# A change to a kernel

A Trainium2 kernel in Tile for eight cores. Each change is traced through the code before it is run; then its result is given, and at the end why.

## The inputs

From the reference program:

~~~python
kernel_name = 'mk_seq_preln_d1_jaxref_r8_4b14d4'
_drawn_inputs = setup_float32
def setup_float32(seed: int=0):
    np.random.seed(seed)
    _w = jnp.asarray
    def _L0_attn_setup():
        import jax, jax.numpy as jnp
        import numpy as np
        HEADS = 16
        def _fm(t):
            return jax.nn.elu(t) + 1.0
        key = jax.random.key(0)
        ks = jax.random.split(key, 9)
        B, N, D = (4, 1024, 128)
        s = 1.0 / np.sqrt(D)
        return {'x': jax.random.normal(ks[0], (B, N, D), dtype=jnp.float32), 'wq': jax.random.normal(ks[1], (D, D), dtype=jnp.float32) * s, 'bq': jnp.zeros((D,), dtype=jnp.float32), 'wk': jax.random.normal(ks[2], (D, D), dtype=jnp.float32) * s, 'bk': jnp.zeros((D,), dtype=jnp.float32), 'wv': jax.random.normal(ks[3], (D, D), dtype=jnp.float32) * s, 'bv': jnp.zeros((D,), dtype=jnp.float32), 'wo': jax.random.normal(ks[4], (D, D), dtype=jnp.float32) * s, 'bo': jnp.zeros((D,), dtype=jnp.float32)}
    _L0_attn_in = _L0_attn_setup()
    def _L0_ffn_setup():
        import jax, jax.numpy as jnp
        import numpy as np
        B, S, D, E, F = (2, 256, 128, 8, 512)
        key = jax.random.key(0)
        ks = jax.random.split(key, 4)
        return {'hidden_states': jax.random.normal(ks[0], (B, S, D), dtype=jnp.float32), 'Wr': jax.random.normal(ks[1], (D, E), dtype=jnp.float32) * (1.0 / np.sqrt(D)), 'W1': jax.random.normal(ks[2], (E, D, F), dtype=jnp.float32) * (1.0 / np.sqrt(D)), 'b1': jnp.zeros((E, F), dtype=jnp.float32), 'W2': jax.random.normal(ks[3], (E, F, D), dtype=jnp.float32) * (1.0 / np.sqrt(F)), 'b2': jnp.zeros((E, D), dtype=jnp.float32)}
    _L0_ffn_in = _L0_ffn_setup()
    _d = {'L0_attn_x': _L0_attn_in['x'], 'L0_attn_wq': _L0_attn_in['wq'], 'L0_attn_bq': _L0_attn_in['bq'], 'L0_attn_wk': _L0_attn_in['wk'], 'L0_attn_bk': _L0_attn_in['bk'], 'L0_attn_wv': _L0_attn_in['wv'], 'L0_attn_bv': _L0_attn_in['bv'], 'L0_attn_wo': _L0_attn_in['wo'], 'L0_attn_bo': _L0_attn_in['bo'], 'L0_ffn_Wr': _L0_ffn_in['Wr'], 'L0_ffn_W1': _L0_ffn_in['W1'], 'L0_ffn_b1': _L0_ffn_in['b1'], 'L0_ffn_W2': _L0_ffn_in['W2'], 'L0_ffn_b2': _L0_ffn_in['b2']}
    _x0 = _d['L0_attn_x']
    _d['L0_attn_x'] = jax.random.normal(jax.random.fold_in(jax.random.key(0), 1), (4, 512, 128), dtype=_x0.dtype)
    del _x0
    return _d
def setup_float32(seed=0):
    import zlib
    import numpy as np
    out = dict(_drawn_inputs(seed))
    spreads = {'L0_attn_bq': (0.0, 2.0),
     'L0_attn_bk': (0.0, 2.0),
     'L0_attn_bv': (0.0, 0.1),
     'L0_attn_bo': (0.0, 0.1),
     'L0_ffn_b1': (0.0, 0.314),
     'L0_ffn_b2': (0.0, 0.1)}
    factors = {}
    for name, (base, spread) in spreads.items():
        noise = np.random.default_rng([zlib.crc32(name.encode()), seed]).standard_normal(out[name].shape)
        drawn = base * np.exp(spread * noise) if base else spread * noise
        out[name] = jnp.asarray(drawn.astype(out[name].dtype))
    for name, factor in factors.items():
        out[name] = (out[name] * factor).astype(out[name].dtype)
    return out
def setup_inputs():
    return {k: jnp.asarray(v).astype(jnp.bfloat16) for k, v in setup_float32(0).items()}
~~~

## The kernel

This version passes the check below.

~~~python
from concourse import bass, libnrt, mybir
F32 = mybir.dt.float32
BF = mybir.dt.bfloat16
U32 = mybir.dt.uint32
I32 = mybir.dt.int32
ACT = mybir.ActivationFunctionType
ALU = mybir.AluOpType
AX = mybir.AxisListType
ENG = mybir.EngineType
CAP = 64
EPS_HI = 134 * 2.0**-27
CAP8_BITS = 0x44000000
def input_shard_spec():
    return {"L0_attn_x": (("core_a", "core_b"), None, None)}
def kernel(tc, ins, outs):
    nc = tc.nc
    out = outs[0]
    W = {k.replace("L0_attn_", "").replace("L0_ffn_", ""): v[tuple(slice(None) for _ in v.shape)] for k, v in ins.items()}
    V, S, T, G, Y = nc.vector, nc.scalar, nc.tensor, nc.gpsimd, nc.sync
    with tc.sbuf_pool(name="sb", bufs=1) as sb, tc.psum_pool(name="ps", bufs=1) as ps:
        def st(shape, dt=BF, name=None):
            return sb.tile(shape, dt, name=name, tag=name)
        def bank(b, shape, name, dt=F32):
            return ps.tile(shape, dt, name=name, tag=f"b{b}")
        with tc.manual_schedule(engines={ENG.PE, ENG.Activation, ENG.DVE, ENG.Pool, ENG.SP}):
            body(tc, nc, W, V, S, T, G, Y, st, bank, out)
def body(tc, nc, W, V, S, T, G, Y, st, bank, out):
    xa = st([128, 4, 128], name="xa")
    wkvq = st([128, 384], name="wkvq")
    wr = st([128, 8], name="wr")
    wo = st([128, 128], name="wo")
    bo = st([128, 1], name="bo")
    w1 = st([128, 8, 512], name="w1")
    w2 = st([128, 8, 512], name="w2")
    bkq = st([128, 256], name="bkq")
    b1 = st([128, 512], name="b1")
    b2 = st([128, 128], name="b2")
    row = st([128, 2, 8], name="row")
    vb1 = st([128, 256], name="vb1")
    Y.dma_start(out=xa[:], in_=W["x"][0].rearrange("(p j) d -> p j d", j=4))
    S.dma_start(out=wkvq[:, 0:128], in_=W["wk"])
    ones = st([128, 128], name="ones")
    eights = st([128, 128], name="eights")
    V.memset(ones[:], 1.0)
    V.memset(bkq[:], 0.0)
    V.memset(bkq[0:2, :], 1.0)
    V.memset(b1[:], 0.0)
    V.memset(b2[:], 0.0)
    ones4 = ones[:].unsqueeze(1).broadcast_to([128, 4, 128])
    Y.dma_start(out=bkq[0:1, 0:128], in_=W["bk"].unsqueeze(0))
    S.dma_start(out=wkvq[:, 256:384], in_=W["wq"])
    S.preload_act_table_set("natural_log_exp_and_others")
    Y.dma_start(out=bkq[0:1, 128:256], in_=W["bq"].unsqueeze(0))
    Y.dma_start(out=wo[:], in_=W["wo"])
    Y.dma_start(out=wr[:], in_=W["Wr"])
    Y.dma_start(out=wkvq[:, 128:256], in_=W["wv"])
    Y.dma_start(out=b1[0:8, :], in_=W["b1"])
    Y.dma_start(out=b2[0:8, :], in_=W["b2"])
    Y.dma_start(out=w1[:], in_=W["W1"].rearrange("e d f -> d e f"))
    Y.dma_start(out=w2[:], in_=W["W2"].rearrange("e (p c) d -> p e (c d)", c=4))
    epsc = st([128, 1], F32, name="epsc")
    neg1 = st([128, 1], F32, name="neg1")
    V.memset(epsc[:], 1e-5)
    V.memset(neg1[:], -1.0)
    CW = st([128, 272], name="CW")
    C, ident = CW[:, 0:128], CW[:, 128:256]
    G.affine_select(ident, ones[:], [[-1, 128]], ALU.is_equal, 0.0, base=0, channel_multiplier=1)
    G.dma_start(out=vb1[:, 0:128], in_=W["bv"].unsqueeze(0).broadcast_to([128, 128]))
    G.dma_start(out=bo[:], in_=W["bo"].unsqueeze(1))
    hpl = G.partition_id() % 2
    G.memset(vb1[:, 128:256], 1.0)
    bm = st([128, 128], name="bm")
    bmt = st([128, 128], name="bmt")
    G.affine_select(bmt[:].rearrange("p (a b) -> p a b", b=8), ones[:].rearrange("p (a b) -> p a b", b=8),
                    [[-8, 16], [0, 8]], ALU.is_ge, 0.0, base=0, channel_multiplier=1)
    G.affine_select(bm[:].rearrange("p (a b) -> p a b", b=8), bmt[:].rearrange("p (a b) -> p a b", b=8),
                    [[8, 16], [0, 8]], ALU.is_ge, 0.0, base=7, channel_multiplier=-1)
    every = [st([128, 8, 128], name=f"every{t}") for t in range(2)]
    V.tensor_scalar(C, ident, 1.0 / 128, None, ALU.subtract)
    V.memset(eights[:], 8.0)
    epsr = st([128, 128], name="epsr")
    V.memset(epsr[:], 0.0)
    V.memset(epsr[0:2, :], 1e-6 - EPS_HI)
    V.memset(epsr[0:1, :], EPS_HI)
    def spin(b, n, k=4):
        warm = bank(b, [128, 512], f"warm{nc.next_id()}")
        for _ in range(n):
            T.matmul(warm[:, 0:128 * k], ones[:], ones4[:, 0:k, :], start=True, stop=True)
    pT = [bank((1, 5)[g], [128, 2, 128], f"pT{g}", BF) for g in range(2)]
    pcwk = bank(0, [128, 128], "pcwk")
    pbk = bank(2, [128, 128], "pbk")
    pcwv = bank(6, [128, 256], "pcwv")
    wc = st([128, 384], name="wc")
    bk1 = st([128, 128], F32, name="bk1")
    stt = st([128, 4, 6], F32, name="stt")
    mv = st([128, 4, 2], F32, name="mv")
    lnv = st([128, 4], F32, name="lnv")
    rs = st([128, 4], F32, name="rs")
    rso = st([128, 2], name="rso")
    xT = st([128, 4, 128], name="xT")
    xs = st([128, 4, 128], name="xs")
    xoT = st([128, 2, 128], name="xoT")
    u1 = st([128, 4, 128], F32, name="u1")
    ek = st([128, 4, 128], name="ek")
    kf = st([128, 4, 128], name="kf")
    spin(7, 4, 4)
    spin(7, 1, 2)
    for j in range(2):
        T.transpose(pT[0][:, j, :], xa[:, j, :], ident)
    T.matmul(pcwk[:], C, wkvq[:, 0:128], start=True, stop=True)
    for j in range(2):
        T.transpose(pT[1][:, j, :], xa[:, 2 + j, :], ident)
    T.matmul(pbk[:], ones[:], bkq[:, 0:128], start=True, stop=True)
    spin(7, 1, 2)
    for j in range(4):
        V.bn_stats(stt[:, j, :], xa[:, j, :])
    for j in range(4):
        V.bn_aggr(mv[:, j, :], stt[:, j, :])
    V.tensor_copy(xT[:, 2:4, :], pT[1][:])
    S.copy(xT[:, 0:2, :], pT[0][:])
    S.copy(wc[:, 0:128], pcwk[:])
    S.copy(bk1[:], pbk[:])
    S.activation(lnv[:], mv[:, :, 1], ACT.Ln, bias=epsc[:], scale=1.0)
    S.activation(rs[:], lnv[:], ACT.Exp, scale=-0.5)
    pkk = [bank((3, 4)[g], [128, 2, 128], f"pkk{g}") for g in range(2)]
    for i in range(2):
        T.matmul(pkk[0][:, i, :], xT[:, i, :], wc[:, 0:128], start=True, stop=True)
    for i in range(2):
        T.matmul(pkk[1][:, i, :], xT[:, 2 + i, :], wc[:, 0:128], start=True, stop=True)
    T.matmul(pcwv[:, 128:256], C, wkvq[:, 256:384], start=True, stop=True)
    spin(7, 1, 4)
    G.tensor_copy(xoT[:], xT[:, bass.ds(hpl, 2, step=2), :])
    G.tensor_copy(rso[:], rs[:, bass.ds(hpl, 2, step=2)])
    def k_in(j):
        V.scalar_tensor_tensor(u1[:, j, :], pkk[j // 2][:, j % 2, :], rs[:, j:j + 1], bk1[:], ALU.mult, ALU.add)
    def k_exp(g):
        S.activation(ek[:, 2 * g:2 * g + 2, :], u1[:, 2 * g:2 * g + 2, :], ACT.Exp, bias=neg1[:], scale=1.0)
    def k_out(E, g):
        sl = slice(2 * g, 2 * g + 2)
        E.scalar_tensor_tensor(kf[:, sl, :], ek[:, sl, :], 1.0, u1[:, sl, :], ALU.min, ALU.max)
    def x_norm(j):
        G.tensor_scalar(xs[:, j, :], xa[:, j, :], rs[:, j:j + 1], None, ALU.mult)
    for j in range(4):
        k_in(j)
    for j in range(2, 4):
        x_norm(j)
    for j in range(2):
        S.activation(xs[:, j, :], xa[:, j, :], ACT.Copy, scale=rs[:, j:j + 1])
    k_exp(0)
    S.copy(wc[:, 256:384], pcwv[:, 128:256])
    k_exp(1)
    prs = bank(1, [128, 2, 128], "prs")
    pwT = bank(0, [128, 128], "pwT", BF)
    woT = st([128, 128], name="woT")
    pset = bank(2, [128, 8], "pset")
    xnT = st([128, 2, 128], name="xnT")
    pq = bank(5, [128, 2, 128], "pq")
    eq_ = st([128, 2, 128], name="eq_")
    qT = st([128, 2, 128], name="qT")
    WO = st([128, 264], name="WO")
    for t in range(2):
        T.matmul(prs[:, t, :], rso[:, t:t + 1].broadcast_to([128, 128]), ident, start=True, stop=True)
    T.matmul(pq[:], bkq[:, 128:256], ones4[:, 0:2, :], start=True, stop=False)
    T.matmul(pset[:], C, wr[:], start=True, stop=True)
    T.transpose(pwT[:], wo[:], ident)
    V.tensor_tensor(xnT[:], xoT[:], prs[:], ALU.mult)
    spin(7, 1, 4)
    T.matmul(pq[:], wc[:, 256:384], xnT[:], start=False, stop=True)
    T.matmul(pcwv[:, 0:128], C, wkvq[:, 128:256], start=True, stop=True)
    spin(7, 1, 1)
    k_out(V, 0)
    S.activation(eq_[:], pq[:], ACT.Exp, bias=neg1[:], scale=1.0)
    k_out(V, 1)
    V.tensor_copy(CW[:, 256:264], pset[:])
    V.tensor_tensor(CW[:, 264:272], pset[:], CW[:, 256:264], ALU.subtract)
    S.copy(woT[:], pwT[:])
    S.copy(wc[:, 128:256], pcwv[:, 0:128])
    V.scalar_tensor_tensor(qT[:], eq_[:], 1.0, pq[:], ALU.min, ALU.max)
    G.tensor_copy(WO[:, 128:256], wo[:])
    G.memset(row[:], 0.0)
    G.iota(row[0:1], [[0, 2], [1, 8]], base=-256, channel_multiplier=0, allow_small_or_imprecise_dtypes=True)
    io8 = st([128, 2, 8], U32, name="io8")
    G.iota(io8[:], [[0, 2], [1, 8]], base=0, channel_multiplier=0)
    up = st([128, 128], name="up")
    G.affine_select(up[:], eights[:], [[1, 128]], ALU.is_gt, 0.0, base=0, channel_multiplier=-1)
    ohs = st([128, 8, CAP], name="ohs")
    G.affine_select(ohs[:], ones[:, 0:CAP].unsqueeze(1).broadcast_to([128, 8, CAP]), [[1, 8], [0, CAP]], ALU.is_equal, 0.0,
                    base=0, channel_multiplier=-1)
    iosl = st([128, 8, CAP], name="iosl")
    G.iota(iosl[:], [[1, 8], [8, CAP]], base=-256, channel_multiplier=0, allow_small_or_imprecise_dtypes=True)
    iocol = st([128, 4], F32, name="iocol")
    G.iota(iocol[0:CAP, :], [[2, 4]], base=-256, channel_multiplier=8, allow_small_or_imprecise_dtypes=True)
    G.iota(iocol[CAP:128, :], [[2, 4]], base=-255, channel_multiplier=8, allow_small_or_imprecise_dtypes=True)
    pM = bank(7, [128, 128], "pM")
    pk0 = bank(4, [128, 128], "pk0")
    pk1 = bank(3, [128, 128], "pk1")
    MT = st([128, 128], name="MT")
    BD = st([128, 2, 128], name="BD")
    pset2 = bank(2, [128, 136], "pset2")
    for j in range(2):
        T.matmul(pM[:], xs[:, j, :], kf[:, j, :], start=(j == 0), stop=False)
    for i in range(2):
        T.matmul(pk1[:], kf[:, i, :], vb1[:, 128:256], start=(i == 0), stop=False)
    for i in range(2):
        T.matmul(pk0[:], kf[:, i, :], vb1[:, 0:128], start=(i == 0), stop=False)
    for j in range(2, 4):
        T.matmul(pM[:], xs[:, j, :], kf[:, j, :], start=False, stop=(j == 3))
    for i in range(2, 4):
        T.matmul(pk1[:], kf[:, i, :], vb1[:, 128:256], start=False, stop=(i == 3))
    for i in range(2, 4):
        T.matmul(pk0[:], kf[:, i, :], vb1[:, 0:128], start=False, stop=False)
    T.matmul(pset2[:, 0:128], woT[:], CW[:, 0:128], start=True, stop=True)
    T.matmul(pset2[:, 128:136], woT[:], CW[:, 256:264], start=True, stop=False)
    T.matmul(pset2[:, 128:136], woT[:], CW[:, 264:272], start=False, stop=True)
    pden = bank(5, [128, 2, 128], "pden")
    T.matmul(pden[:], epsr[:], ones4[:, 0:2, :], start=True, stop=False, skip_group_check=True)
    S.copy(MT[:], pM[:])
    S.copy(WO[:, 0:128], pset2[:, 0:128])
    S.copy(WO[:, 256:264], pset2[:, 128:136])
    V.tensor_tensor(BD[:, 1, :], pk1[:], bm[:], ALU.mult)
    T.matmul(pk0[:], MT[:], wc[:, 128:256], start=False, stop=True)
    V.tensor_tensor(BD[:, 0, :], pk0[:], bm[:], ALU.mult)
    p2 = [bank((0, 3)[t], [128, 256], f"p2{t}") for t in range(2)]
    plv = bank(6, [128, 8], "plv")
    plc = bank(7, [128, 8 + 16], "plc")
    pl = [plv[:, 0:8], plc[:, 0:8]]
    pcm = plc[:, 8:24]
    lz = st([128, 2, 128], F32, name="lz")
    zz = st([128, 2, 128], F32, name="zz")
    sc = st([128, 2, 128], name="sc")
    bob = bo[:].broadcast_to([128, 128])
    pnum = bank(1, [128, 2, 128], "pnum")
    for t in range(2):
        T.matmul(pden[:, t, :], BD[:, 1, :], qT[:, t, :], start=False, stop=True, skip_group_check=True)
    for t in range(2):
        T.matmul(pnum[:, t, :], BD[:, 0, :], qT[:, t, :], start=True, stop=True)
    for t in range(2):
        S.activation(lz[:, t, :], pden[:, t, :], ACT.Ln)
    for t in range(2):
        S.activation(zz[:, t, :], lz[:, t, :], ACT.Exp, scale=-1.0)
    for t in range(2):
        T.matmul(p2[t][:], xoT[:, t, :], CW[:, 0:256], start=True, stop=False, skip_group_check=True)
    for t in range(2):
        T.matmul(pl[t], xoT[:, t, :], CW[:, 256:264], start=True, stop=False, skip_group_check=True)
        T.matmul(pl[t], xoT[:, t, :], CW[:, 264:272], start=False, stop=False, skip_group_check=True)
    for t in range(2):
        T.matmul(p2[t][:], bob, CW[:, 0:256], start=False, stop=False, skip_group_check=True)
        T.matmul(pl[t], bob, CW[:, 256:264], start=False, stop=False, skip_group_check=True)
        T.matmul(pl[t], bob, CW[:, 264:272], start=False, stop=False, skip_group_check=True)
    T.matmul(pcm[:, 0:16], ones[:], row[:].rearrange("p a b -> p (a b)"), start=False, stop=False, skip_group_check=True)
    for t in range(2):
        V.tensor_tensor(sc[:, t, :], pnum[:, t, :], zz[:, t, :], ALU.mult)
    for t in range(2):
        T.matmul(pl[t], sc[:, t, :], WO[:, 256:264], start=False, stop=True, skip_group_check=True)
        T.matmul(p2[t][:], sc[:, t, :], WO[:, 0:256], start=False, stop=True, skip_group_check=True)
    sq = st([128, 2, 128], name="sq")
    ssq = st([128, 2], F32, name="ssq")
    ln2 = st([128, 2], F32, name="ln2")
    cm = st([128, 1], F32, name="cm")
    rn2 = st([128, 2], F32, name="rn2")
    hr = st([128, 2], F32, name="hr")
    l8 = st([128, 2, 8], F32, name="l8")
    ix = st([128, 2, 8], U32, name="ix")
    eqn = st([128, 2, 8], name="eqn")
    dl = st([128, 2, 8], F32, name="dl")
    vj = st([128, 2, 8], F32, name="vj")
    v = st([128, 2], F32, name="v")
    vb = st([128, 2], name="vb")
    xn2 = st([128, 2, 128], name="xn2")
    x2s = st([128, 2, 128], F32, name="x2s")
    P = [st([128, 2, 4, CAP], name=f"P{q}") for q in range(2)]
    PT = st([128, 4, 2, 128], name="PT")
    def hidden_bias(i, dst):
        for k in range(2):
            c = 2 * (i % 2) + k
            T.matmul(dst[:, k], b1[:, c::4], ohs[:, 4 * (i // 2):4 * (i // 2) + 4, :], start=(k == 0), stop=False, skip_group_check=True)
    pre = []
    def hidden_bank(b):
        pre.append(bank(b, [128, 2, 4, CAP], f"pre{b}"))
        hidden_bias(len(pre) - 1, pre[-1])
    hidden_bank(4)
    hidden_bank(2)
    for t in range(2):
        S.activation(sq[:, t, :], p2[t][:, 0:128], ACT.Square, accum_out=ssq[:, t:t + 1])
    for t in range(2):
        V.max(l8[:, t, :], pl[t])
    for t in range(2):
        V.max_index(ix[:, t, :], l8[:, t, :], pl[t])
    V.tensor_tensor(eqn[:], io8[:], ix[:, :, 0:1].broadcast_to([128, 2, 8]), ALU.is_equal)
    V.tensor_tensor(dl[:], l8[:], l8[:, :, 0:1].broadcast_to([128, 2, 8]), ALU.subtract)
    T.matmul(pcm[:, 0:8], up[:], eqn[:, 0, :], start=False, stop=True, skip_group_check=True)
    T.matmul(pcm[:, 8:16], up[:], eqn[:, 1, :], start=False, stop=False, skip_group_check=True)
    T.matmul(pcm[:, 8:16], eights[:], eqn[:, 0, :], start=False, stop=True, skip_group_check=True)
    ptot = bank(1, [128, 8], "ptot")
    for t in range(2):
        T.matmul(ptot[:], eights[:], eqn[:, t, :], start=(t == 0), stop=(t == 1))
    S.activation(ln2[:], ssq[:], ACT.Ln, bias=epsc[:], scale=1.0 / 128)
    S.activation(rn2[:], ln2[:], ACT.Exp, scale=-0.5)
    for t in range(2):
        S.activation(xn2[:, t, :], p2[t][:, 0:128], ACT.Copy, scale=rn2[:, t:t + 1])
    for t in range(2):
        V.scalar_tensor_tensor(vj[:, t, :], pcm[:, 8 * t:8 * t + 8], 1.0, eqn[:, t, :], ALU.mult, ALU.mult, accum_out=v[:, t:t + 1])
    S.preload_act_table_set("gelu_and_others")
    def dispatch(codes):
        for q in range(2):
            for t in range(2):
                V.tensor_scalar(P[q][:, t], iosl[:, 4 * q:4 * q + 4, :], codes[:, t:t + 1], None, ALU.is_equal)
    V.tensor_reduce(cm[:], ptot[:], AX.X, ALU.max)
    dispatch(v)
    G.tensor_copy(vb[:], v[:])
    def hidden(i, dst, src):
        for k in range(2):
            c = 2 * (i % 2) + k
            for j in range(4):
                e = 4 * (i // 2) + j
                T.matmul(dst[:, k, j, :], w1[:, e, c::4], src[:, e, :], start=False, stop=True, skip_group_check=True)
    def slot_bias(dst, g0, firsts):
        for k in range(len(dst)):
            g = g0 + k
            T.matmul(dst[k], ohs[:, 2 * g:2 * g + 2, :].rearrange("p a b -> p (a b)"), b2[:],
                     start=(k in firsts), stop=False, skip_group_check=True)
    def project(q, dst, src, c, js=range(4)):
        for j in js:
            e = 4 * q + j
            T.matmul(dst[e // 2][CAP * (e % 2):CAP * (e % 2) + CAP, :], src[:, c, j, :], w2[:, e, 128 * c:128 * c + 128],
                     start=False, stop=(c == 3), skip_group_check=True)
    hidden_bank(6)
    hidden_bank(7)
    pg = [bank((5, 1)[q], [128, 4, CAP], f"pg{q}") for q in range(2)]
    xe = st([128, 8, CAP], name="xe")
    for q in range(2):
        for t in range(2):
            T.matmul(pg[q][:], xn2[:, t, :], P[q][:, t], start=(t == 0), stop=(t == 1))
    ALLE = (ENG.PE, ENG.Activation, ENG.DVE, ENG.Pool, ENG.SP)
    regs = nc.alloc_registers("over", engines=ALLE)
    reg = {r.engine: r for r in regs}
    def load_most(e):
        nc.reg_load(reg[e], cm[0:1, 0:1].bitcast(I32))
    load_most(ENG.Pool)
    load_most(ENG.SP)
    V.tensor_copy(xe[:, 0:4, :], pg[0][:])
    V.tensor_copy(xe[:, 4:8, :], pg[1][:])
    V.tensor_scalar(hr[:], rn2[:], 0.5, None, ALU.mult)
    V.tensor_tensor(dl[:], dl[:], hr[:].unsqueeze(2).broadcast_to([128, 2, 8]), ALU.mult)
    th = st([128, 2, 8], F32, name="th")
    es = st([128, 2], F32, name="es")
    ta = st([128, 2, 8], F32, name="ta")
    tb = st([128, 2, 8], F32, name="tb")
    pmx = st([128, 2], F32, name="pmx")
    vr = st([128, 2, 128], name="vr")
    for t in range(2):
        G.memset(every[t][:], 0.0)
    h = [st([128, 4, 4, CAP], name=f"h{q}") for q in range(2)]
    osb = st([128, 4, 128], name="osb")
    pvr = bank(5, [128, 2, 128], "pvr")
    poA = bank(1, [128, 2, 128], "poA")
    for i in range(4):
        hidden(i, pre[i], xe)
        if i == 0:
            for t in range(2):
                T.matmul(pvr[:, t, :], vb[:, t:t + 1].broadcast_to([128, 128]), ident, start=True, stop=True)
            V.tensor_copy(vr[:], pvr[:])
        if i == 1:
            S.activation(th[:], dl[:], ACT.Tanh)
        if i == 2:
            load_most(ENG.Activation)
        if i < 3:
            S.activation(h[i // 2][:, 2 * (i % 2):2 * (i % 2) + 2], pre[i][:], ACT.Gelu)
    for m in range(2):
        S.activation(h[1][:, 2:4, 2 * m:2 * m + 2], pre[3][:, :, 2 * m:2 * m + 2], ACT.Gelu)
    poB = [bank((5, 4)[g], [128, 128], f"poB{g}") for g in range(2)]
    po = [poA[:, 0, :], poA[:, 1, :], poB[0][:], poB[1][:]]
    slot_bias(po[0:2], 0, (0,))
    slot_bias(po[2:4], 2, (0, 1))
    load_most(ENG.PE)
    for c in range(4):
        project(0, po, h[0], c)
    def match(g, dst, codes):
        V.tensor_scalar(dst[:, g], codes[:], iocol[:, g:g + 1], None, ALU.is_equal)
    V.tensor_scalar(ta[:], th[:], -1.0, 1.0, ALU.mult, ALU.add)
    match(0, PT, vr)
    V.reciprocal(ta[:], ta[:])
    match(1, PT, vr)
    load_most(ENG.DVE)
    V.scalar_tensor_tensor(tb[:], th[:], 1.0, ta[:], ALU.add, ALU.mult)
    V.tensor_reduce(es[:], tb[:], AX.X, ALU.add)
    match(2, PT, vr)
    V.reciprocal(pmx[:], es[:])
    match(3, PT, vr)
    V.tensor_copy(osb[:, 0:2, :], poA[:])
    y = st([128, 2, 128], name="y")
    yp = [bank((2, 7)[t], [128, 128], f"yp{t}") for t in range(2)]
    def combine(g):
        for t in range(2):
            T.matmul(yp[t][:], PT[:, g, t, :], osb[:, g, :], start=(g == 0), stop=(g == 3))
    for c in range(2):
        project(1, po, h[1], c)
    for m in range(2):
        for c in (2, 3):
            project(1, po, h[1], c, (2 * m, 2 * m + 1))
    V.tensor_copy(osb[:, 2, :], po[2])
    for t in range(2):
        S.copy(x2s[:, t, :], p2[t][:, 128:256])
    S.copy(osb[:, 3, :], po[3])
    combine(0)
    combine(1)
    combine(2)
    combine(3)
    vq = st([128, 2], F32, name="vq")
    vlo = st([128, 2], F32, name="vlo")
    vqb = st([128, 2], name="vqb")
    left = st([1, 1], I32, name="left")
    def more():
        V.tensor_scalar(vq[:], vq[:], -8.0 * CAP, None, ALU.add)
        V.tensor_scalar(vlo[:], vq[:], -256.0, -2048.0, ALU.is_lt, ALU.mult)
        V.tensor_tensor(vqb[:], vq[:], vlo[:], ALU.add)
        dispatch(vq)
        xe2 = st([128, 8, CAP], name="xe2")
        pg2 = bank(0, [128, 8, CAP], "pg2")
        for q in range(2):
            for t in range(2):
                T.matmul(pg2[:, 4 * q:4 * q + 4, :], xn2[:, t, :], P[q][:, t], start=(t == 0), stop=(t == 1))
        V.tensor_copy(xe2[:], pg2[:])
        h2 = [st([128, 4, 4, CAP], name=f"h2{q}") for q in range(2)]
        for i in range(4):
            pr = bank((3, 6)[i % 2], [128, 2, 4, CAP], f"pr{i}")
            hidden_bias(i, pr)
            hidden(i, pr, xe2)
            S.activation(h2[i // 2][:, 2 * (i % 2):2 * (i % 2) + 2], pr[:], ACT.Gelu)
        PT2 = st([128, 4, 2, 128], name="PT2")
        vr2 = st([128, 2, 128], name="vr2")
        pv2 = bank(0, [128, 2, 128], "pv2")
        for t in range(2):
            T.matmul(pv2[:, t, :], vqb[:, t:t + 1].broadcast_to([128, 128]), ident, start=True, stop=True)
        V.tensor_copy(vr2[:], pv2[:])
        for g in range(4):
            match(g, PT2, vr2)
        po2 = bank(3, [128, 4, 128], "po2")
        pos = [po2[:, g, :] for g in range(4)]
        slot_bias(pos, 0, (0,))
        for q in range(2):
            for c in range(4):
                project(q, pos, h2[q], c)
        osb2 = st([128, 4, 128], name="osb2")
        V.tensor_copy(osb2[:], po2[:])
        yp2 = bank(0, [128, 2, 128], "yp2")
        for t in range(2):
            for g in range(4):
                T.matmul(yp2[:, t, :], PT2[:, g, t, :], osb2[:, g, :], start=(g == 0), stop=(g == 3))
        for t in range(2):
            V.scalar_tensor_tensor(x2s[:, t, :], yp2[:, t, :], pmx[:, t:t + 1], x2s[:, t, :], ALU.mult, ALU.add)
    fv = nc.snap(regs, min_val=0, max_val=2**31 - 1)
    with tc.If(fv > CAP8_BITS):
        V.tensor_copy(left[:], cm[0:1, :])
        V.tensor_copy(vq[:], v[:])
        lv = nc.values_load(left[0:1, 0:1], min_val=1, max_val=8 * 256)
        with tc.For_i(1, (lv + (8 * CAP - 1)) // (8 * CAP), 1):
            more()
    for t in range(2):
        V.scalar_tensor_tensor(y[:, t, :], yp[t][:], pmx[:, t:t + 1], x2s[:, t, :], ALU.mult, ALU.add)
    with tc.collective(replica_groups=[list(range(8))], shared_outs=[every[0][:], every[1][:]], sems=2) as cc:
        for arm in tc.SwitchCoreId([ENG.Pool]):
            r = arm.logical % 8
            root = libnrt.PhysicalAddress.from_phys(
                libnrt.logical_to_physical_core_id(arm.logical - r, arm.node_id_4), node_id=arm.node_id_4)
            mask = libnrt.get_dma_mask_from_physical(arm.pa.phys, root.phys)
            for t in range(2):
                cc.remote_dma(every[t][:, r, :], y[:, t, :], remote_sem=cc.sems[t], pid=root.pnc,
                              routing_id=root.rid, dma_engine_mask=mask)
            if r == 0:
                for t in range(2):
                    cc.wait_inc(cc.sems[t], 96, acquire=[every[t][:]])
    for t in range(2):
        Y.dma_start(out=out.rearrange("b (p t h) d -> t p b (h d)", h=2, t=2)[t],
                    in_=every[t][:].rearrange("p (b h) d -> p b (h d)", h=2))
~~~

## The check

Each version is built for the chip and then run in the instruction-level simulator with its race detector on. The run must end, and the outputs must be finite and agree with the reference within bounds. A version can fail by a data race, a semaphore race, a deadlock, NaN or inf, wrong values, a read of memory that it has not written, or a refusal by the build. The simulator fills memory that was never written with NaN and refuses most reads of bytes that still belong to an earlier tile. Tile gives a tile its slot at its first write; tiles of one tag take their slots in the order in which the code first writes them, while other ready work may be reordered; a deadlock over slots is found when the kernel is built. The race detector takes semaphore waits and drains, with what follows from them, as order. Queue order serves between TensorE's matmuls and transposes, except in the row-tile case below; on another engine it does not order a compute instruction's write after an earlier compute instruction's read, whatever the distance. It also counts as data races, when nothing orders them, two engines on one PSUM bank and 32-partition quadrant, reads included; two matmuls from different row tiles of one tiling mode into one bank and quadrant; and two Pool instructions in which different Q7 cores both read or both write the same 16 partitions, the cores being counted from each operand's start partition. A wait on an engine's compute instruction covers its earlier compute instructions. Most reads of SBUF or PSUM bytes last written under another tensor's name are refused, padding included.

## Change 1, to the kernel above

~~~diff
--- before.py
+++ after.py
@@ -268,15 +268,14 @@
     vb = st([128, 2], name="vb")
     xn2 = st([128, 2, 128], name="xn2")
     x2s = st([128, 2, 128], F32, name="x2s")
-    P = [st([128, 2, 4, CAP], name=f"P{q}") for q in range(2)]
+    P = [st([128, 2, 2, CAP], name=f"P{g}") for g in range(4)]
     PT = st([128, 4, 2, 128], name="PT")
-    def hidden_bias(i, dst):
-        for k in range(2):
-            c = 2 * (i % 2) + k
-            T.matmul(dst[:, k], b1[:, c::4], ohs[:, 4 * (i // 2):4 * (i // 2) + 4, :], start=(k == 0), stop=False, skip_group_check=True)
+    def hidden_bias(g, dst):
+        for c in range(4):
+            T.matmul(dst[:, c], b1[:, c::4], ohs[:, 2 * g:2 * g + 2, :], start=(c == 0), stop=False, skip_group_check=True)
     pre = []
     def hidden_bank(b):
-        pre.append(bank(b, [128, 2, 4, CAP], f"pre{b}"))
+        pre.append(bank(b, [128, 4, 2, CAP], f"pre{b}"))
         hidden_bias(len(pre) - 1, pre[-1])
     hidden_bank(4)
     hidden_bank(2)
@@ -301,36 +300,38 @@
     for t in range(2):
         V.scalar_tensor_tensor(vj[:, t, :], pcm[:, 8 * t:8 * t + 8], 1.0, eqn[:, t, :], ALU.mult, ALU.mult, accum_out=v[:, t:t + 1])
     S.preload_act_table_set("gelu_and_others")
-    def dispatch(codes):
-        for q in range(2):
-            for t in range(2):
-                V.tensor_scalar(P[q][:, t], iosl[:, 4 * q:4 * q + 4, :], codes[:, t:t + 1], None, ALU.is_equal)
+    def place(g, t, codes):
+        V.tensor_scalar(P[g][:, t], iosl[:, 2 * g:2 * g + 2, :], codes[:, t:t + 1], None, ALU.is_equal)
     V.tensor_reduce(cm[:], ptot[:], AX.X, ALU.max)
-    dispatch(v)
+    for g in range(2):
+        for t in range(2):
+            place(g, t, v)
+    place(2, 0, v)
     G.tensor_copy(vb[:], v[:])
-    def hidden(i, dst, src):
-        for k in range(2):
-            c = 2 * (i % 2) + k
-            for j in range(4):
-                e = 4 * (i // 2) + j
-                T.matmul(dst[:, k, j, :], w1[:, e, c::4], src[:, e, :], start=False, stop=True, skip_group_check=True)
-    def slot_bias(dst, g0, firsts):
-        for k in range(len(dst)):
-            g = g0 + k
-            T.matmul(dst[k], ohs[:, 2 * g:2 * g + 2, :].rearrange("p a b -> p (a b)"), b2[:],
-                     start=(k in firsts), stop=False, skip_group_check=True)
-    def project(q, dst, src, c, js=range(4)):
-        for j in js:
-            e = 4 * q + j
-            T.matmul(dst[e // 2][CAP * (e % 2):CAP * (e % 2) + CAP, :], src[:, c, j, :], w2[:, e, 128 * c:128 * c + 128],
-                     start=False, stop=(c == 3), skip_group_check=True)
+    def hidden(g, dst, src):
+        for c in range(4):
+            for j in range(2):
+                T.matmul(dst[:, c, j, :], w1[:, 2 * g + j, c::4], src[:, 2 * g + j, :], start=False, stop=True, skip_group_check=True)
+    def slot_bias(dst, g, first):
+        T.matmul(dst, ohs[:, 2 * g:2 * g + 2, :].rearrange("p a b -> p (a b)"), b2[:],
+                 start=first, stop=False, skip_group_check=True)
+    def project(g, dst, src, cs=range(4)):
+        for c in cs:
+            for j in range(2):
+                T.matmul(dst[CAP * j:CAP * j + CAP, :], src[:, c, j, :], w2[:, 2 * g + j, 128 * c:128 * c + 128],
+                         start=False, stop=(c == 3), skip_group_check=True)
     hidden_bank(6)
     hidden_bank(7)
     pg = [bank((5, 1)[q], [128, 4, CAP], f"pg{q}") for q in range(2)]
     xe = st([128, 8, CAP], name="xe")
-    for q in range(2):
-        for t in range(2):
-            T.matmul(pg[q][:], xn2[:, t, :], P[q][:, t], start=(t == 0), stop=(t == 1))
+    def gather(g):
+        dst = pg[g // 2][:, 2 * (g % 2):2 * (g % 2) + 2, :]
+        for t in range(2):
+            T.matmul(dst, xn2[:, t, :], P[g][:, t], start=(g % 2 == 0 and t == 0), stop=(t == 1), skip_group_check=True)
+    def gathered(g):
+        V.tensor_copy(xe[:, 2 * g:2 * g + 2, :], pg[g // 2][:, 2 * (g % 2):2 * (g % 2) + 2, :])
+    gather(0)
+    gather(1)
     ALLE = (ENG.PE, ENG.Activation, ENG.DVE, ENG.Pool, ENG.SP)
     regs = nc.alloc_registers("over", engines=ALLE)
     reg = {r.engine: r for r in regs}
@@ -338,10 +339,11 @@
         nc.reg_load(reg[e], cm[0:1, 0:1].bitcast(I32))
     load_most(ENG.Pool)
     load_most(ENG.SP)
-    V.tensor_copy(xe[:, 0:4, :], pg[0][:])
-    V.tensor_copy(xe[:, 4:8, :], pg[1][:])
-    V.tensor_scalar(hr[:], rn2[:], 0.5, None, ALU.mult)
-    V.tensor_tensor(dl[:], dl[:], hr[:].unsqueeze(2).broadcast_to([128, 2, 8]), ALU.mult)
+    gathered(0)
+    gathered(1)
+    place(2, 1, v)
+    for t in range(2):
+        place(3, t, v)
     th = st([128, 2, 8], F32, name="th")
     es = st([128, 2], F32, name="es")
     ta = st([128, 2, 8], F32, name="ta")
@@ -350,58 +352,63 @@
     vr = st([128, 2, 128], name="vr")
     for t in range(2):
         G.memset(every[t][:], 0.0)
-    h = [st([128, 4, 4, CAP], name=f"h{q}") for q in range(2)]
+    h = [st([128, 4, 2, CAP], name=f"h{g}") for g in range(4)]
     osb = st([128, 4, 128], name="osb")
     pvr = bank(5, [128, 2, 128], "pvr")
-    poA = bank(1, [128, 2, 128], "poA")
-    for i in range(4):
-        hidden(i, pre[i], xe)
-        if i == 0:
-            for t in range(2):
-                T.matmul(pvr[:, t, :], vb[:, t:t + 1].broadcast_to([128, 128]), ident, start=True, stop=True)
-            V.tensor_copy(vr[:], pvr[:])
-        if i == 1:
-            S.activation(th[:], dl[:], ACT.Tanh)
-        if i == 2:
-            load_most(ENG.Activation)
-        if i < 3:
-            S.activation(h[i // 2][:, 2 * (i % 2):2 * (i % 2) + 2], pre[i][:], ACT.Gelu)
+    hidden(0, pre[0], xe)
+    gather(2)
+    hidden(1, pre[1], xe)
+    gather(3)
+    for t in range(2):
+        T.matmul(pvr[:, t, :], vb[:, t:t + 1].broadcast_to([128, 128]), ident, start=True, stop=True)
+    gathered(2)
+    gathered(3)
+    hidden(2, pre[2], xe)
+    hidden(3, pre[3], xe)
+    V.tensor_scalar(hr[:], rn2[:], 0.5, None, ALU.mult)
+    V.tensor_tensor(dl[:], dl[:], hr[:].unsqueeze(2).broadcast_to([128, 2, 8]), ALU.mult)
+    V.tensor_copy(vr[:], pvr[:])
+    S.activation(h[0][:], pre[0][:], ACT.Gelu)
+    S.activation(h[1][:], pre[1][:], ACT.Gelu)
+    load_most(ENG.Activation)
+    S.activation(h[2][:], pre[2][:], ACT.Gelu)
     for m in range(2):
-        S.activation(h[1][:, 2:4, 2 * m:2 * m + 2], pre[3][:, :, 2 * m:2 * m + 2], ACT.Gelu)
-    poB = [bank((5, 4)[g], [128, 128], f"poB{g}") for g in range(2)]
-    po = [poA[:, 0, :], poA[:, 1, :], poB[0][:], poB[1][:]]
-    slot_bias(po[0:2], 0, (0,))
-    slot_bias(po[2:4], 2, (0, 1))
-    load_most(ENG.PE)
-    for c in range(4):
-        project(0, po, h[0], c)
+        S.activation(h[3][:, 2 * m:2 * m + 2], pre[3][:, 2 * m:2 * m + 2], ACT.Gelu)
+    S.activation(th[:], dl[:], ACT.Tanh)
     def match(g, dst, codes):
         V.tensor_scalar(dst[:, g], codes[:], iocol[:, g:g + 1], None, ALU.is_equal)
-    V.tensor_scalar(ta[:], th[:], -1.0, 1.0, ALU.mult, ALU.add)
-    match(0, PT, vr)
-    V.reciprocal(ta[:], ta[:])
-    match(1, PT, vr)
-    load_most(ENG.DVE)
-    V.scalar_tensor_tensor(tb[:], th[:], 1.0, ta[:], ALU.add, ALU.mult)
-    V.tensor_reduce(es[:], tb[:], AX.X, ALU.add)
-    match(2, PT, vr)
-    V.reciprocal(pmx[:], es[:])
-    match(3, PT, vr)
-    V.tensor_copy(osb[:, 0:2, :], poA[:])
+    po = [bank((1, 5, 4, 6)[g], [128, 128], f"po{g}") for g in range(4)]
     y = st([128, 2, 128], name="y")
     yp = [bank((2, 7)[t], [128, 128], f"yp{t}") for t in range(2)]
     def combine(g):
         for t in range(2):
             T.matmul(yp[t][:], PT[:, g, t, :], osb[:, g, :], start=(g == 0), stop=(g == 3))
-    for c in range(2):
-        project(1, po, h[1], c)
-    for m in range(2):
-        for c in (2, 3):
-            project(1, po, h[1], c, (2 * m, 2 * m + 1))
-    V.tensor_copy(osb[:, 2, :], po[2])
+    slot_bias(po[0][:], 0, True)
+    load_most(ENG.PE)
+    project(0, po[0], h[0])
+    slot_bias(po[1][:], 1, True)
+    project(1, po[1], h[1])
+    slot_bias(po[2][:], 2, True)
+    slot_bias(po[3][:], 3, True)
+    project(2, po[2], h[2])
+    project(3, po[3], h[3], (0, 1))
+    project(3, po[3], h[3], (2, 3))
+    match(0, PT, vr)
+    match(1, PT, vr)
+    load_most(ENG.DVE)
+    V.tensor_copy(osb[:, 0, :], po[0][:])
+    match(2, PT, vr)
+    match(3, PT, vr)
+    V.tensor_copy(osb[:, 1, :], po[1][:])
+    V.tensor_copy(osb[:, 2, :], po[2][:])
     for t in range(2):
         S.copy(x2s[:, t, :], p2[t][:, 128:256])
-    S.copy(osb[:, 3, :], po[3])
+    S.copy(osb[:, 3, :], po[3][:])
+    V.tensor_scalar(ta[:], th[:], -1.0, 1.0, ALU.mult, ALU.add)
+    V.reciprocal(ta[:], ta[:])
+    V.scalar_tensor_tensor(tb[:], th[:], 1.0, ta[:], ALU.add, ALU.mult)
+    V.tensor_reduce(es[:], tb[:], AX.X, ALU.add)
+    V.reciprocal(pmx[:], es[:])
     combine(0)
     combine(1)
     combine(2)
@@ -414,19 +421,21 @@
         V.tensor_scalar(vq[:], vq[:], -8.0 * CAP, None, ALU.add)
         V.tensor_scalar(vlo[:], vq[:], -256.0, -2048.0, ALU.is_lt, ALU.mult)
         V.tensor_tensor(vqb[:], vq[:], vlo[:], ALU.add)
-        dispatch(vq)
         xe2 = st([128, 8, CAP], name="xe2")
         pg2 = bank(0, [128, 8, CAP], "pg2")
-        for q in range(2):
+        for g in range(4):
             for t in range(2):
-                T.matmul(pg2[:, 4 * q:4 * q + 4, :], xn2[:, t, :], P[q][:, t], start=(t == 0), stop=(t == 1))
+                place(g, t, vq)
+        for g in range(4):
+            for t in range(2):
+                T.matmul(pg2[:, 2 * g:2 * g + 2, :], xn2[:, t, :], P[g][:, t], start=(t == 0), stop=(t == 1))
         V.tensor_copy(xe2[:], pg2[:])
-        h2 = [st([128, 4, 4, CAP], name=f"h2{q}") for q in range(2)]
-        for i in range(4):
-            pr = bank((3, 6)[i % 2], [128, 2, 4, CAP], f"pr{i}")
-            hidden_bias(i, pr)
-            hidden(i, pr, xe2)
-            S.activation(h2[i // 2][:, 2 * (i % 2):2 * (i % 2) + 2], pr[:], ACT.Gelu)
+        h2 = [st([128, 4, 2, CAP], name=f"h2{g}") for g in range(4)]
+        for g in range(4):
+            pr = bank((3, 6)[g % 2], [128, 4, 2, CAP], f"pr{g}")
+            hidden_bias(g, pr)
+            hidden(g, pr, xe2)
+            S.activation(h2[g][:], pr[:], ACT.Gelu)
         PT2 = st([128, 4, 2, 128], name="PT2")
         vr2 = st([128, 2, 128], name="vr2")
         pv2 = bank(0, [128, 2, 128], "pv2")
@@ -436,11 +445,9 @@
         for g in range(4):
             match(g, PT2, vr2)
         po2 = bank(3, [128, 4, 128], "po2")
-        pos = [po2[:, g, :] for g in range(4)]
-        slot_bias(pos, 0, (0,))
-        for q in range(2):
-            for c in range(4):
-                project(q, pos, h2[q], c)
+        for g in range(4):
+            slot_bias(po2[:, g, :], g, g == 0)
+            project(g, po2[:, g, :], h2[g])
         osb2 = st([128, 4, 128], name="osb2")
         V.tensor_copy(osb2[:], po2[:])
         yp2 = bank(0, [128, 2, 128], "yp2")
~~~

### Trace

1. Hunks in diff order.
 - `P` goes from two tiles [128,2,4,64] to four [128,2,2,64], tags P0 to P3. `hidden_bias(g, dst)` loops c over 0..3 into `dst[:, c]`. The `pre` tiles become [128,4,2,64] on the same banks 4, 2, 6, 7.
 - `dispatch` becomes `place(g, t, codes)`. Five places are issued early: P0, P1 and half of P2. `hidden`, `slot_bias` and `project` go per expert pair. `gather`/`gathered` replace the pg loop on banks 5 and 1.
 - xe copies are per pair, places 2,1 and 3,* follow, and hr/dl move down.
 - `h` becomes four [128,4,2,64] tiles. The loop over i is unrolled, and Tanh goes after the last Gelu. `po` becomes four tiles on banks 1, 5, 4, 6. The ta/tb/es/pmx chain moves behind the osb copies.
 - Two hunks of `more()`: places and gathers for four g, h20 to h23, and `po2` filled per g.

2. Shapes of `P` and `place`. For g=3, t=1, `P[3][:, 1]` is [128,2,64] and `iosl[:, 6:8, :]` is [128,2,64]. The codes are an fp32 [128,1] scalar, legal on the Vector engine. iosl[e,s] = e+8s-256 is sliced on e, so slot meaning is unchanged. Bytes per partition: four tiles of 512 equal two of 1024. `h` is four of 1024 against two of 2048. Space is unchanged.

3. `hidden_bias`: for g=0, c=0, lhsT is `b1[:, 0::4]` [128,128], rhs `ohs[:, 0:2, :]` is 128 columns, and `dst[:, 0]` is 128 columns. Four c give 512 fp32, one bank. start is true at c=0 only. Does c=1 add onto an old tenant? The Trainium skill's PSUM page says a first matmul clears the whole bank's bits, and a later one without the flag overwrites where the bit is clear. Columns 128..511 are thus overwritten. c=3 behaves alike.
 All 128 partitions are written, so no quadrant is partial.

4. `hidden(g)`: g=0, c=0, j=0 writes `dst[:, 0, 0, :]` from `w1[:, 0, 0::4]` and `xe[:, 0, :]`. Last, g=3, c=3, j=1: expert 7, `w1[:, 7, 3::4]`. The bias for column block j comes from ohs expert 2g+j. They agree, and each bit is set by the bias, so the matmul accumulates.

5. `gather`. gather(0), t=0 has start true on pg[0] columns 0..127, and t=1 adds. gather(1), t=0 has start false on columns 128..255: bits were cleared by gather(0) and not set since, so it overwrites, and t=1 adds. gather(2) starts pg[1] anew and gather(3) repeats the pattern. No start falls in the middle of an open group.
 Could gathered(0) read bank 5 while gather(1) writes it? Both gathers are written before `gathered(0)`, and Tile serialises any two engines on one bank within a tensor. gathered(0) therefore waits for gather(1). gather(3) likewise precedes gathered(2). Closed.

6. Does each gather have its operands? gather(2) reads `P[2][:, 0]` from `place(2, 0, v)` and `P[2][:, 1]` from `place(2, 1, v)`, written in the text before `gather(2)`. P3 is filled by the loop after it. xe pairs 2 and 3 are written by gathered(2), (3) before `hidden(2, ...)`. hidden(0) and hidden(1) read xe 0..3 only. The new xe writes to rows 4..7 do not touch those bytes.

7. Slots of bank 5: pg0 (gather 0), pvr, po1. pvr's first matmul is after gather(3) and needs gathered(1) done, which precedes place(3,*) on the Vector queue. gather(3) already needs those places, so no cycle. po1 needs the vr copy.
 Bank 1: ptot, pg1 (first write now gather(2)), po0. ptot is last read by the cm reduction, ahead of the places. po0 waits for gathered(3).
 Bank 4: pre0, po2, after Gelu 0. Bank 6: plv, pre2, po3, after Gelu 2. Banks 2 and 7: pre1 and pre3, then yp0 and yp1, after Gelu 1 and the two halves of Gelu 3.
 First writes in the text follow these orders.

8. Deadlock across queues. PE: gather 0,1, hidden 0, gather 2, hidden 1, gather 3, pvr, hidden 2,3, slot_bias and projects, combine. Vector: gathered 0,1, places, gathered 2,3, hr, dl, vr copy, match 0,1, osb0, match 2,3, osb1, osb2, ta chain. Scalar: Gelu 0,1,2,3, Tanh, x2s, osb3.
 The vr copy needs pvr, which is ahead of hidden(2). osb0 needs project(0), which needs Gelu 0 and gathered(3). The ta chain needs Tanh, which needs dl, earlier on Vector. osb3 needs project(3), ahead of combine. combine needs osb and PT. Every edge points backward. No cycle.

9. `project` and `slot_bias`: slot_bias writes [128,128] with start true on each private bank, covering experts 2g and 2g+1 at partitions 0..63 and 64..127. project writes 64-partition halves with start false, K=128. j=1 goes to partitions 64:128. These are column tiles of one row tile, and the bits are set, so they add. W2 columns `128*c` pair with h index c (f=4p+c), matching `c::4` in w1.
 For g=3 the split is on c: `h[3][:, 0:2]` serves cs (0,1), and `h[3][:, 2:4]` serves (2,3). All four c run and stop is at c=3. osb row g keeps the meaning combine expects with iocol.

10. Softmax chain: hr is from rn2, dl is scaled before Tanh, and pmx is finished before the If and before the final `V.scalar_tensor_tensor(y...)`. `more()` reads pmx too. Tanh follows Gelu, the set being preloaded; the order Tanh/Gelu does not matter to values.

11. `more()`: pg2 is 512 columns in one bank, with start for each g at t=0. Clearing bits after g=0 has finished leaves its data, and t=1 adds to its own set columns. P is rewritten after PE reads, which Tile orders. pr alternates banks 3 and 6; bank 6's previous tenant is now po3, whose last reader `S.copy(osb[:, 3, :], po[3][:])` precedes the If. Bank 3's p2[1] is last read by the x2s copy, also earlier.
 po2 starts at g=0 only; slot_bias(1) finds clear bits and overwrites, then project adds. `dispatch` and `pos` have no remaining use.

12. Names: do new tiles collide? SBUF "h2" (g=2) against "h20".."h23": distinct tags. PSUM: `f"po{g}"` gives "po2" on tag b4, and `more()` has "po2" on tag b3. The tags, hence slots, differ. In bytes, bank 4 is written and read only by the main po[2], and bank 3 only by the other, so neither is read under a foreign writer. Whether the builder minds two equal names is not shown by the printed lines. Default names come from variables, and loop tiles repeat those, which points to repeats being tolerated. This is left as a residual risk.

13. Weighing: no certain fault was found. The riskiest new access is the partial-bank gather with start false beside reads of the same bank. It is closed by gather(1) and gather(3) standing before their `gathered` calls, and by start at the even g clearing the bank. The repeated name "po2" is the only open doubt, and it would show as a refusal by the build. The forecast is that the version passes.

Verdict before the run: it passes the check (chance of passing: 84 in 100).

### Result

The version passed the check.

## Why change 1 passed

A near version read memory that it had not written, or went out of bounds:

~~~text
concourse.bass_interp.WorkerFailure: Worker process crashed during simulation: 1 (exit code 1), 2 (exit code 1), 3 (exit code 1), 4 (exit code 1), 5 (exit code 1), 6 (exit code 1), 7 (exit code 1), 8 (exit code 1)
Worker 1 raised RuntimeError: Attempt to read data for psum tensor pg1_408 (id: 34) accessed memory that's potentially conflicting with
- pnum_311 (line 24, id: 27)
- ptot_380 (line 24, id: 30)
~~~

From that version to this one:

~~~diff
--- before.py
+++ after.py
@@ -345,8 +345,4 @@
     for t in range(2):
         place(3, t, v)
-    gathered(2)
-    gathered(3)
-    V.tensor_scalar(hr[:], rn2[:], 0.5, None, ALU.mult)
-    V.tensor_tensor(dl[:], dl[:], hr[:].unsqueeze(2).broadcast_to([128, 2, 8]), ALU.mult)
     th = st([128, 2, 8], F32, name="th")
     es = st([128, 2], F32, name="es")
@@ -366,6 +362,10 @@
     for t in range(2):
         T.matmul(pvr[:, t, :], vb[:, t:t + 1].broadcast_to([128, 128]), ident, start=True, stop=True)
+    gathered(2)
+    gathered(3)
     hidden(2, pre[2], xe)
     hidden(3, pre[3], xe)
+    V.tensor_scalar(hr[:], rn2[:], 0.5, None, ALU.mult)
+    V.tensor_tensor(dl[:], dl[:], hr[:].unsqueeze(2).broadcast_to([128, 2, 8]), ALU.mult)
     V.tensor_copy(vr[:], pvr[:])
     S.activation(h[0][:], pre[0][:], ACT.Gelu)
~~~

The change delays the first write of `pg[1]` to `gather(2)`, which now stands after `hidden(0, pre[0], xe)`. The place where this could most easily have broken is the read of that tile: `gathered(2)` and `gathered(3)` copy `pg[1]` out of bank 1, whose earlier tenants include `pnum` and `ptot`. In the passing text both calls stand after `gather(2)`, `gather(3)` and the `pvr` matmuls, so the copies depend on the matmuls that write `pg1`, and `hidden(2, pre[2], xe)` follows the copies.

The near version had `gathered(2)` and `gathered(3)` directly after the `place(3, t, v)` loop, ahead of both gathers. With no earlier write of `pg[1]` there was nothing for the copy to depend on. Its message fits this: the read of `pg1_408` met bytes that potentially conflict with `pnum_311` and `ptot_380`, two earlier tenants of tag `b1`. The deciding rule comes from the check's text and the message: a tile gets its slot at its first write, and most reads of bytes that still belong to an earlier tile are refused. The same diff also moves the `hr` and `dl` lines, which touch no bank and play no part in that message.

On a chip. No chip run of this version is shown, and a pass in the simulator leaves that open.

The trace in hindsight. The forecast was right. Step 5 states the order that decided it, "gather(3) likewise precedes gathered(2)", though it uses it only against two engines on one bank and not against a read before the first write; step 6 confirmed that xe pairs 2 and 3 are filled before `hidden(2, pre[2], xe)`. 

Step 8 is incomplete in its Scalar order: "Gelu 0,1,2,3, Tanh, x2s, osb3" leaves out `load_most(ENG.Activation)`, which stands between Gelu 1 and Gelu 2. Its Vector list likewise leaves out `load_most(ENG.DVE)`, and its PE list `load_most(ENG.PE)`. All three loads read `cm`, written before the places, so the finding of no cycle holds.

The result settles the doubt of step 12: a second tile named `po2`, on tag `b3` beside the one on `b4`, was accepted. That step rested on a guess about the builder. Its sentence that bank 4 is used "only by the main po[2], and bank 3 only by the other" is false as written: bank 4 also holds `pkk1`, `pk0` and `pre0`, and bank 3 also holds `pkk0`, `pk1`, `p21`, `pr0` and `pr2`. It is true only of the two tiles named `po2`, which share no bank.

To carry over. When a change splits a producer and its copy-out into groups and delays some of the producers, check that each copy of a shared-tag PSUM tile still stands in the text after the writes of the bytes that it copies.
